# A change to a kernel

A Trainium2 kernel in raw Bass. Each change is traced through the code before it is run; then its result is given, and at the end why.

## The inputs

From the reference program:

~~~python
kernel_name = 'mk_xattn_ffn_d2_seqx_r4_22eaa5'
~~~

The reference program's inputs, by name, type and shape:

~~~text
x: float32 [4, 1024, 256]
ctx_1024: float32 [4, 77, 256]
mask_1x1xSxS2_fk1: float32 [1, 1, 1024, 77]
mask_Bx1xSxS2_bk1: bool [4, 1, 1024, 77]
L0_xattn_wq_w: float32 [256, 256]
L0_xattn_wq_b: float32 [256]
L0_xattn_wk_w: float32 [256, 256]
L0_xattn_wk_b: float32 [256]
L0_xattn_wv_w: float32 [256, 256]
L0_xattn_wv_b: float32 [256]
L0_xattn_wo_w: float32 [256, 256]
L0_xattn_wo_b: float32 [256]
L0_ffn_router: float32 [256, 8]
L0_ffn_experts_gate: float32 [8, 256, 128]
L0_ffn_experts_up: float32 [8, 256, 128]
L0_ffn_experts_down: float32 [8, 128, 256]
L0_ffn_shared_gate: float32 [256, 256]
L0_ffn_shared_up: float32 [256, 256]
L0_ffn_shared_down: float32 [256, 256]
L1_xattn_Wq: float32 [256, 256]
L1_xattn_bq: float32 [256]
L1_xattn_Wk: float32 [256, 256]
L1_xattn_bk: float32 [256]
L1_xattn_Wv: float32 [256, 256]
L1_xattn_bv: float32 [256]
L1_xattn_Wo: float32 [256, 256]
L1_xattn_bo: float32 [256]
L1_ffn_ln1_g: float32 [256]
L1_ffn_ln1_b: float32 [256]
L1_ffn_w1: float32 [1024, 256]
L1_ffn_b1: float32 [1024]
L1_ffn_ln2_g: float32 [1024]
L1_ffn_ln2_b: float32 [1024]
L1_ffn_w2: float32 [256, 1024]
L1_ffn_b2: float32 [256]
~~~

## The kernel

This version passes the check below. Parts that the changes do not touch are left out, as marked.

~~~python
from contextlib import ExitStack
import numpy as np
import concourse.bass as bass
from concourse import mybir
F32 = mybir.dt.float32
F32R = mybir.dt.float32r
BF16 = mybir.dt.bfloat16
U8 = mybir.dt.uint8
ALU = mybir.AluOpType
ACT = mybir.ActivationFunctionType
AX = mybir.AxisListType
P = 128
B, SQ, D = 4, 1024, 256
SK = 77
HEADS, DH = 16, 16
G = D // P
HG = HEADS // G
T = B * SQ // P
TB = SQ // P
CK = -(-HG * SK // P)
LASTK = HG * SK - (CK - 1) * P
QH = P // 4
PAIRS = HG // 2
ROWS_OF_HEADS = P // QH
HQ = HG // ROWS_OF_HEADS
NE, TOPK, DE, DS = 8, 2, 128, 256
CH = NE + DS // P
# ... lines 28 to 33 stand in the diff
TURNS = 3
TOKENS = T * P
REGION = TOKENS
HALF = GW // 2
NH = TOPK * TOKENS // HALF + NE
NQ = NH // 2
# ... lines 40 to 46 stand in the diff
READY = 2
XT = T - 10
OFFSETS = (0, TB, 2 * TB, XT, T)
MLP_ROWS = ("g1", "c1", "b1", "g2", "c2", "b2")
EPS = 1e-5
# ... lines 52 to 55 left out
def piece(t, width):
    return bass.ds(t * width, width)
def hold(dve, sem, value, spare):
    dve.wait_ge(sem, value)
    dve.memset(spare, 0.0)
def count(eng, sem, n):
    if n > 0:
        eng.wait_ge(sem, n)
# ... lines 64 to 66 left out
def run_steps(eng, step, lead, lag=0):
    first, last = lag, T - lead
# ... lines 69 to 88 left out
def factors(dve, sb, tiles, v, y, n, s_y, s_f, to=("rs", "nm")):
# ... lines 90 to 115 left out
def offset_x(pool, sb, part):
    first, behind = OFFSETS[part:part + 2]
    own = sb["b2"][:].rearrange("p (a d) -> p a d", a=1).broadcast_to([P, behind - first, D])
    pool.dma_start(sb["x"][:, first:behind, :], own, accum_op=ALU.add).then_inc(sb["biased"][part], 16)
# ... lines 120 to 152 left out
def mixed_rows(dram, a, first, n):
    at = 1 + a * TOKENS + first * P
# ... lines 155 to 160 left out
def keys_phase(nc, dram, sb):
    with ExitStack() as ctx:
        sem = lambda n: taken(ctx, nc, sb, n + sb["tag"])
        sbt = lambda n, s, d=F32: ctx.enter_context(nc.sbuf_tensor(n + sb["tag"], s, d))
        s_c, s_masks = sem("const_step"), sem("masks")
        s_bn, s_var, s_y, s_f = (sem(n) for n in ("tile_stats", "variance", "inv_root", "factor_step"))
        st = sbt("tile_st", [P, TB, 6])
        vr, yr = sbt("var", [P, TB]), sbt("root", [P, TB])
        s_kt, s_kc, s_rep, s_v, s_vb, s_m, s_bvb, s_bo = (sem(n) for n in (
# ... lines 170 to 183 left out
        def _(sp):
            sp.dma_start(sb["ctx"][:], drows(dram["ctx"])).then_inc(sb["att_in"][0], 16)
            sp.dma_start(sb["aw"][0][:], drows(dram["aw"][0])).then_inc(sb["att_in"][0], 16)
            for b in range(B):
                if b == 1:
                    sp.wait_ge(sb["att_in"][0], 16 * 4)
# ... lines 190 to 198 left out
        def _(pool):
# ... lines 200 to 205 left out
            pool.affine_select(out=sb["hm8"][:], in_=sb["hm8"][:], compare_op=ALU.is_ge, fill=0.0,
                               base=0, pattern=[[-DH, HG]], channel_multiplier=1).then_inc(s_c, 1)
            pool.affine_select(out=sb["kmask"][:], in_=sb["kmask"][:], compare_op=ALU.is_ge, fill=0.0,
                               base=0, pattern=[[P, CK], [-SK, HG]], channel_multiplier=1).then_inc(s_c, 1)
            pool.wait_ge(s_c, 7)
            pool.affine_select(out=sb["hm8"][:], in_=sb["hm8"][:], compare_op=ALU.is_ge, fill=0.0,
                               base=DH - 1, pattern=[[DH, HG]], channel_multiplier=-1).then_inc(s_c, 1)
            pool.affine_select(out=sb["kmask"][:], in_=sb["kmask"][:], compare_op=ALU.is_ge, fill=0.0,
                               base=SK - 1, pattern=[[-P, CK], [SK, HG]], channel_multiplier=-1).then_inc(s_c, 1)
# ... lines 215 to 220 left out
            for c in range(CK):
                h = 2 * first_pair(c)
                own = sb["kmask"][:, c, h:h + 4].rearrange("p (h a) -> p h a", a=1).broadcast_to([P, 4, DH])
                pool.tensor_copy(sb["sel"][:, c, :].rearrange("p (h d) -> p h d", d=DH), own).then_inc(s_masks, 1)
            pool.affine_select(out=sb["ident"][:], in_=sb["ident"][:], compare_op=ALU.not_equal, fill=1.0,
                               base=0, pattern=[[-1, P]], channel_multiplier=1)
            pool.affine_select(out=sb["lower"][:], in_=sb["lower"][:], compare_op=ALU.is_ge, fill=0.0,
# ... lines 228 to 236 stand in the diff
            pool.affine_select(out=sb["tri"][:], in_=sb["tri"][:], compare_op=ALU.is_ge, fill=0.0,
                               base=-1, pattern=[[1, P]], channel_multiplier=-1)
        @block.scalar
        def _(act):
            for n in range(2):
                done = sb["att_in"][n]
                act.dma_start(sb["bqkv"][n][:], dram["bqkv"][n].rearrange("p (a g) -> p a g", g=G)).then_inc(done, 16)
                act.dma_start(sb["bo"][n][:], dram["bo"][n].broadcast_to([P, D])).then_inc(done, 16)
                if n == 0:
                    act.dma_start(sb["mask"][:], drows(dram["m0"])).then_inc(sb["m0_in"], 16)
            act.preload_act_table_set("natural_log_exp_and_others")
            arrived(act)
            for b in range(B):
# ... lines 250 to 252 left out
                act.activation(rep[b % 2][:, :, 0:HG * SK].rearrange("p g (a n) -> p g a n", n=SK),
                               c.broadcast_to([P, G, HG, SK]), ACT.Copy)
# ... lines 255 to 258 left out
        def _(dve):
# ... lines 260 to 273 left out
            for k in range(G):
                last = dve.tensor_scalar(bvb[:, k, :], sb["ones"][:], bqkv[:, 2, k:k + 1], None, ALU.mult)
            last.then_inc(s_bvb, 1)
# ... lines 277 to 279 left out
            dve.wait_ge(sb["m0_in"], 16)
# ... lines 281 to 284 left out
            for t in range(TB):
                last = dve.bn_stats(st[:, t, :], sb["x"][:, t, :])
            last.then_inc(s_bn, 1)
            values(2)
            dve.wait_ge(s_bn, 1)
            for t in range(TB):
                last = dve.bn_aggr(sb["mv"][:, t, :], st[:, t, :])
            last.then_inc(s_bn, 1)
# ... lines 293 to 323 left out
def raw_part(sb, n):
    return sb["rep"][n // 2][:, (n % 2) * PIECE:(n % 2 + 1) * PIECE].rearrange("p (k d) -> p k d", d=D)
def raw_piece(dram, n):
    if n < CH:
        return dram["gu"][:, n * D:(n + 1) * D].rearrange("(k p) d -> p k d", p=P)
    c = 2 * (n - CH)
    return dram["dn"][c * P:(c + 2) * P, :].rearrange("(c p) d -> p c d", p=P)
def attention_phase(nc, dram, sb, layer):
    tag = sb["tag"]
    spent, sb["spent"] = sb["spent"] if layer else [], [] if layer else sb["spent"]
    with ExitStack() as ctx:
        sem = lambda n: taken(ctx, nc, sb, n + tag)
        sbt = lambda n, s, d=F32: ctx.enter_context(nc.sbuf_tensor(n + tag, s, d))
# ... lines 337 to 341 left out
        if layer == 1:
            (x_normed, x_step, rows_ok, x_max, x_unit, x_inverse, x_round, x_diag) = (sem(n) for n in (
                "x_normed", "x_step", "rows_ok", "x_max", "x_unit", "x_inverse", "x_round", "x_diag"))
            first_joined = sem("first_joined")
# ... lines 346 to 368 left out
        joined = sem("joined")
        if layer == 1:
            s_m, s_abs, s_tot, s_q, s_clip, y_in = (sem(n) for n in (
                "first_step", "abs_sums", "abs_total", "quant_step", "clipped", "y_in"))
            head_turned, head_copied, w_rounded = (sem(n) for n in ("head_turned", "head_copied", "w_rounded"))
            s_scaled = sem("scaled")
# ... lines 375 to 384 left out
        X, K, V, sel, MV = sb["x"], sb["K"], sb["V"], sb["sel"], sb["mv"]
# ... lines 386 to 388 left out
        if layer == 0:
# ... lines 390 to 393 left out
            (first_normed, first_turned, first_high, first_low, router_split) = (sem(n) for n in (
# ... lines 395 to 419 left out
        rounds = [[(h + r, h) for h in range(PAIRS)] for r in range(2)]
        @block.sync
        def _(sp):
            if layer == 0:
                rows = lambda ap: ap.rearrange("(k p) n -> p k n", p=P)
# ... lines 425 to 444 stand in the diff
                    sp.dma_start(yb[a], mixed_rows(dram, a, TB, TB)).then_inc(y_in, 16)
                for name in ("w1", "w2"):
                    sp.dma_start(sb[name][:], rows(dram[name])).then_inc(sb["w_in"], 16)
                for name in MLP_ROWS:
                    sp.dma_start(sb[name][:], dram[name].broadcast_to(list(sb[name].shape))).then_inc(sb["mlp_in"], 16)
        @block.gpsimd
        def _(pool):
# ... lines 452 to 455 left out
            def shift(t, u):
                pool.wait_ge(maxed, t + 1)
                heads = sm[u][:].rearrange("p (h k) -> p h k", k=SK)
                pool.tensor_tensor(heads, heads,
                                   mx[u][:].rearrange("p (h a) -> p h a", a=1).broadcast_to([P, HEADS, SK]),
                                   ALU.subtract).then_inc(shifted, 1)
            def bias(t):
                pool.wait_ge(normed, t + 1)
                pool.tensor_tensor(X[:, t, :], X[:, t, :], bo[:], ALU.add).then_inc(biased, 1)
            def residue(n):
                pool.wait_ge(sb["split_high"], n + 1)
                pool.tensor_tensor(weight_piece(sb, 1, n), raw_part(sb, n % RAW),
                                   weight_piece(sb, 0, n).bitcast(F32), ALU.subtract).then_inc(sb["split_low"], 1)
            def join(n, a):
# ... lines 470 to 474 left out
                pool.tensor_tensor(X[:, own, :], X[:, own, :], yb[a][:, 2 * n:2 * (n + 1), :], ALU.add).then_inc(joined, 1)
            def second_pair():
                own = X[:, AHEAD:ST, :]
                pool.wait_ge(sb["y_in"][1], 16 * (ST - AHEAD + 1))
                pool.tensor_tensor(own, own, sb["sx"][0][:, AHEAD:ST, 0:D], ALU.add).then_inc(first_joined, 1)
# ... lines 480 to 490 left out
            def rows_of(t):
                if t == ROWS[0]:
                    pool.wait_ge(sb["mlp_in"], 16 * len(MLP_ROWS))
# ... lines 494 to 510 left out
            def behind(t):
# ... lines 512 to 516 left out
                if t in offset_at:
                    part = offset_at.index(t)
                    if part == 0:
                        pool.wait_ge(sb["mlp_in"], 16 * len(MLP_ROWS))
# ... lines 521 to 566 left out
        def _(pe):
# ... lines 568 to 605 left out
            def weigh(t, u):
                count(pe, o_norm, t)
                for g in range(G):
                    pe.wait_ge(pt_sb, J * t + g + 2)
                    for r in range(2):
                        for what in range(2):
                            for c, h in rounds[r]:
                                own = slice(h * QH, (h + 1) * QH)
                                of = slice((h - first_pair(c)) * QH, (h - first_pair(c) + 1) * QH)
                                left = sel[:, c, of] if what else V[:, t // TB, g, c, of]
                                at = what * D + g * P
# ... lines 617 to 634 left out
            def head_turn():
                pe.wait_ge(masked, T)
                pe.wait_ge(x_round, 2)
                for n in range(2):
                    for k in range(G):
                        at = n * D + k * P
# ... lines 641 to 695 left out
        def _(act):
# ... lines 697 to 707 left out
            def q_out(t, u):
                act.wait_ge(q_ps, t + 1)
                count(act, scored, t - 1)
                for g in range(G):
                    last = act.activation(q[u][:, g * P:(g + 1) * P], asked(g), ACT.Identity,
                                          bias=bqkv[:, 0, g:g + 1])
                last.then_inc(q_sb, 1)
# ... lines 715 to 733 left out
            def round_weights(n):
                act.wait_ge(sb["raw_in"][n % RAW], 16 * (n // RAW + 1))
                act.activation(weight_piece(sb, 0, n), raw_part(sb, n % RAW), ACT.Copy).then_inc(sb["split_high"], 1)
            def step(t, u, has):
# ... lines 738 to 744 left out
                if layer == 0 and 0 <= t - SPLIT_FROM < PIECES:
# ... lines 746 to 754 left out
                if has(3):
                    xt_out(t + 3, 1 - u)
                if has(1):
                    exp(t + 1, 1 - u)
# ... lines 759 to 766 stand in the diff
            def high_first(j):
                act.wait_ge(first_turned, j + 1)
                act.activation(sb["xh_first"][opening(j)], turned_bank(j), ACT.Copy).then_inc(first_high, 1)
            def with_weights(t, u, has):
# ... lines 771 to 776 left out
                if layer == 1:
# ... lines 778 to 781 left out
                    if t in ABS:
                        n, half = ABS.index(t) // 2, halves[ABS.index(t) % 2]
                        act.wait_ge(sb["w_in"], 2 * 16)
# ... lines 785 to 795 left out
        def _(dve):
# ... lines 797 to 806 left out
            def largest(t, u):
                dve.wait_ge(masked, t + 1)
                dve.tensor_reduce(mx[u][:], sm[u][:].rearrange("p (h k) -> p h k", k=SK),
                                  AX.X, ALU.max).then_inc(maxed, 1)
# ... lines 811 to 820 left out
            def add(t):
                dve.wait_ge(projected, t + 1)
                dve.wait_ge(biased, t + 1)
                dve.tensor_tensor(X[:, t, :], pA[:, 0:D], X[:, t, :], ALU.add).then_inc(added, 1)
            def stats(t, u):
                dve.wait_ge(added, t + 1)
                dve.bn_stats(st[u][:], X[:, t, :]).then_inc(stated, 1)
# ... lines 828 to 835 left out
            def early_stats(t):
# ... lines 837 to 845 left out
                for n in ahead(t):
                    dve.bn_stats(early[:, n, :], X[:, n, :]).then_inc(early_st, 1)
# ... lines 848 to 886 left out
            def split_router():
                dve.wait_ge(sb["moe_in"], 16)
# ... lines 889 to 894 left out
            def low_first(j):
                dve.wait_ge(first_high, j + 1)
                dve.tensor_tensor(sb["xl_first"][opening(j)], turned_bank(j), sb["xh_first"][opening(j)].bitcast(F32),
                                  ALU.subtract).then_inc(first_low, 1)
# ... lines 899 to 929 left out
def moe_phase(nc, dram, sb):
    tag = sb["tag"]
    spent, sb["spent"] = sb["spent"], []
    with ExitStack() as ctx:
        sem = lambda n: taken(ctx, nc, sb, n + tag)
        sbt = lambda n, s, d=F32: ctx.enter_context(nc.sbuf_tensor(n + tag, s, d))
        pst = lambda n, s, d=F32: ctx.enter_context(nc.psum_tensor(n + tag, s, d))
        (variances, roots, factor_step, const_ok, normed, xt_ps, xh_ok, xl_ok, l_ps, r_chain, dist, exped, sel_ok,
         place_ps, pos_rd, placed, gu_ps, silued, h_ok, hh_ok, hl_ok, dn_ps, added, tb, table_ok) = (sem(n) for n in (
# ... lines 939 to 941 left out
        (q_turned, q_high, q_low, q_meta, m_step, q_wg, q_gated, q_silued, q_mixed, q_hh, q_hl, q_down, q_out,
         ys_free, rows_free) = (sem(n) for n in (
             "q_turned", "q_high", "q_low", "q_meta", "m_step", "q_wg", "q_gated", "q_silued", "q_mixed",
             "q_hh", "q_hl", "q_down", "q_out", "ys_free", "rows_free"))
        l_sb, lt_ps, s_bvb, s_bo, s_kt, s_kc, s_rep, s_v, s_vb, joined, s_bn, s_var, s_y, s_f = (sem(n) for n in (
# ... lines 947 to 949 left out
        loaded = [sem(f"loaded{u}") for u in range(2)]
# ... lines 951 to 956 left out
        lg = sbt("lg", [P, GW])
        xh, xl = ([sb[n + "_first"], sbt(n + "_second", [P, G, GW], F32R)] for n in ("xh", "xl"))
        sg, hf = pair("sg", [P, GW]), pair("hf", [P, GW])
        hh, hl = pair("hh", [P, GW], F32R), pair("hl", [P, GW], F32R)
        lt, rank, ds_, ex, en = (sbt(n, [P, ST, NE]) for n in ("lt", "rank", "ds", "ex", "en"))
        top, sums = sbt("top", [P, ST]), sbt("sums", [P, 2, ST])
        gt, eq = sbt("gt", [P, ST, NE, NE]), sbt("eq", [P, ST, NE, NE])
        chosen = sbt("chosen", [P, TOPK, ST, NE])
        selb = pair("selb", [P, ST + 1, NE])
# ... lines 966 to 972 stand in the diff
        owner, offset = sbt("owner", [P, NH]), sbt("offset", [P, NH])
        tab_row, tab_w = (sbt(n, [P, NH], mybir.dt.int32) for n in ("tab_row", "tab_w"))
        sx = sb["sx"]
        mt = pair("mt", [P, ST, 2, NE])
        spill, aside = sbt("spill", [P, 2, ST]), pair("aside", [P, ST])
        cfd = sbt("cfd", [P, NQ * ST * 2])
        qidx = sbt("qidx", [P, NQ * ST], mybir.dt.uint32)
        with nc.sbuf_tensor("rows_third" + tag, [P, ST, ROW], F32) as third:
            rows = [*sx, third]
# ... lines 982 to 988 left out
        pGU = [pst(f"pGU{i}", [P, 2, GW]) for i in range(2)]
# ... lines 990 to 993 left out
        last, other = (NQ - 1) % 2, NQ % 2
        bK = pGU[other]
        bV = (pGU[last][:].rearrange("p a n -> p (a n)"), pD[:].rearrange("p j d -> p (j d)"))
# ... lines 997 to 999 left out
        X = sb["x"][:].rearrange("p t d -> p (t d)")
# ... lines 1001 to 1004 left out
        totals = pL[:, 4 * ST * NE:4 * ST * NE + NE]
        per_tile = lambda ap: ap.rearrange("p (j a) -> p j a", a=1).broadcast_to([P, ST, NE])
        per_expert = lambda ap, n: ap.rearrange("p (a e) -> p a e", a=1).broadcast_to([P, n, NE])
        per_half = lambda ap: ap.rearrange("p (n a) -> p n a", a=1).broadcast_to([P, NH, NE])
        def three(pe, out, ah, al, bh, bl, first, last):
            pe.matmul(out, ah, bh, start=first, stop=False)
            pe.matmul(out, ah, bl, start=False, stop=False)
            return pe.matmul(out, al, bh, start=False, stop=last)
        @block.sync
        def _(sp):
            sp.sem_inc(rows_free, THIRDS * ST)
            for g in range(NG):
                for j in range(ST):
                    sp.wait_ge(moved[g % THIRDS][j], 16 * TOPK * (g // THIRDS + 1))
                    sp.sem_inc(rows_free, 1)
            sp.wait_ge(table_ok, 1)
            for q in range(NQ):
                if q >= 2:
                    sp.wait_ge(q_turned, 2 * (q - 1))
                    sp.wait_ge(q_meta, q - 1)
                for half in range(2):
                    n, to = 2 * q + half, sx[q % 2][:, half * (ST // 2):(half + 1) * (ST // 2), :]
                    at = sp.value_load(tab_row[0:1, n:n + 1], min_val=0, max_val=NE * REGION - HALF)
                    sp.dma_start(to, dram["slots"][bass.ds(at, HALF), :].rearrange("(p j) d -> p j d", j=ST // 2)
                                 ).then_inc(loaded[q % 2], 16)
            sp.wait_ge(q_turned, 2 * NQ)
            sp.wait_ge(q_meta, NQ)
            for u in range(2):
                sp.wait_ge(out_moved[u], 16 * ST * ((NQ + 1 - u) // 2))
            for a in range(TOPK):
                sp.dma_start(sx[a][:, 0:AHEAD, 0:D], mixed_rows(dram, a, 0, AHEAD)).then_inc(sb["y_in"][0], 16)
            sp.dma_start(sx[0][:, AHEAD:ST, 0:D], mixed_rows(dram, 0, AHEAD, ST - AHEAD)).then_inc(sb["y_in"][1], 16)
            for n in range(ST - AHEAD):
                sp.dma_start(rep[n][:, ST * D:(ST + 1) * D].rearrange("p (j d) -> p j d", d=D),
                             mixed_rows(dram, 1, AHEAD + n, 1)).then_inc(sb["y_in"][1], 16)
            for a in range(TOPK):
                sp.dma_start(ys[a], mixed_rows(dram, a, ST, ST)).then_inc(sb["y_in"][2], 16)
        @block.gpsimd
# ... lines 1043 to 1049 stand in the diff
                    for a in range(TOPK):
                        at = (g * TOPK + a) * ST + j
                        pool.indirect_dma_start(dram["slots"][:], bass.IndirectOffsetOnAxis(idx[:, at:at + 1], 0),
                                                rows[g % THIRDS][:, j, :], None).then_inc(moved[g % THIRDS][j], 16)
            for q in range(NQ):
                pool.wait_ge(q_out, q + 2)
                for j in range(ST):
                    at = q * ST + j
                    pool.indirect_dma_start(dram["mixed"][:], bass.IndirectOffsetOnAxis(qidx[:, at:at + 1], 0),
# ... lines 1059 to 1063 left out
        def _(pe):
# ... lines 1065 to 1099 left out
            def gate_up(s, u, c, a):
# ... lines 1101 to 1103 left out
                at = a * P
# ... lines 1105 to 1111 left out
            def down(s, c):
                n = 2 * s + c
                pe.wait_ge(hl_ok, n + 3)
                if c == 0:
                    pe.wait_ge(added, s + 1)
# ... lines 1117 to 1138 left out
            pe.wait_ge(sb["split_low"], PIECES)
            gate_up(0, 0, 0, 0)
            route_back(0)
            for s in range(NG - 1):
                group(s, s % 2)
            gate_up(NG - 1, 1, 0, 1)
            gate_up(NG - 1, 1, 1, 0)
            find(NG - 1, 1, True)
            gate_up(NG - 1, 1, 1, 1)
            keep_busy(pe, sb, pX, 4)
            down(NG - 1, 0)
            keep_busy(pe, sb, pX, 10)
# ... lines 1151 to 1157 stand in the diff
                pe.wait_ge(loaded[u], 32 * (h + 1))
                pe.wait_ge(q_low, 2 * q + 1)
                for k in range(G):
                    for j in range(ST):
                        mm = pe.transpose(bX[k][:, j * P:(j + 1) * P], sx[u][:, j, k * P:(k + 1) * P], sb["ident"][:])
                    mm.then_inc(q_turned, 1)
            def quad_gate_up(q, u):
# ... lines 1165 to 1167 left out
                for half in range(2):
                    own = slice(half * HALF, (half + 1) * HALF)
                    for a in range(2):
                        for k in range(G):
                            at = k * D + a * P
                            mm = three(pe, pGU[u][:, a, own], wb[u][:, half, at:at + P],
                                       wb[u][:, half, G * D + at:G * D + at + P],
                                       xh[u][:, k, own], xl[u][:, k, own], k == 0, k == G - 1)
                mm.then_inc(q_gated, 1)
            def quad_down(q, u):
                pe.wait_ge(q_hl, q + 3)
                pe.wait_ge(q_out, q + 1)
                for j in range(ST):
                    if j % 2 == 0:
                        n = 2 * q + j // 2
                        at = pe.value_load(tab_w[0:1, n:n + 1], min_val=0, max_val=(NE - 1) * WC)
# ... lines 1184 to 1226 left out
        def _(act):
# ... lines 1228 to 1231 left out
            def norm(g, j):
# ... lines 1233 to 1236 left out
                act.activation(rows[g % THIRDS][:, j, 0:D], X[:, piece(t, D)], ACT.Identity, scale=RS[:, bass.ds(t, 1)],
                               bias=NM[:, bass.ds(t, 1)]).then_inc(normed, 1)
# ... lines 1239 to 1293 left out
            def gate_up_weights(q, u):
                act.wait_ge(q_gated, q + 1)
                for half in range(2):
                    n = 2 * q + half
                    at = act.value_load(tab_w[0:1, n:n + 1], min_val=0, max_val=(NE - 1) * WC)
                    last = act.activation(wb[u][:, half, :], flat_w[:, bass.ds(at, 2 * G * D)], ACT.Copy)
                last.then_inc(q_wg, 1)
# ... lines 1301 to 1326 left out
        def _(dve):
# ... lines 1328 to 1331 left out
            dve.sem_inc(added, 1)
            dve.sem_inc(q_low, 1)
            dve.sem_inc(q_mixed, 2)
            dve.sem_inc(q_hl, 2)
            dve.sem_inc(q_out, 1)
# ... lines 1337 to 1342 stand in the diff
            dve.wait_ge(const_ok, 1)
            dve.tensor_scalar(base[:], nth[:, 0:NE], float(REGION), None, ALU.mult)
            def x_low(g, u, j):
                dve.wait_ge(xh_ok, ST * g + j + 1)
                own = slice(j * P, (j + 1) * P)
                dve.tensor_tensor(xl[u][:, :, own], pX[:, 0:D].rearrange("p (k n) -> p k n", k=G),
                                  f32(xh[u][:, :, own]), ALU.subtract).then_inc(xl_ok, 1)
            R = 17
            bcast = lambda ap, n: ap.rearrange("p (a j) e -> p a (j e)", a=1).broadcast_to([P, n, ST * NE])
            def compare(g):
# ... lines 1353 to 1356 left out
                dve.tensor_reduce(top[:], lt[:], AX.X, ALU.max).then_inc(r_chain, 1)
                mine = lt[:].rearrange("p j (e a) -> p j e a", a=1).broadcast_to([P, ST, NE, NE])
                other = lt[:].rearrange("p j (a e) -> p j a e", a=1).broadcast_to([P, ST, NE, NE])
                dve.tensor_tensor(eq[:], other, mine, ALU.is_equal).then_inc(r_chain, 1)
                dve.tensor_tensor(gt[:], other, mine, ALU.is_gt).then_inc(r_chain, 1)
            def choose(g, u):
                r = R * g
                dve.wait_ge(r_chain, r + 3)
                dve.scalar_tensor_tensor(ds_[:], lt[:], -1.0, per_tile(top[:]), ALU.add, ALU.subtract).then_inc(dist, 1)
# ... lines 1366 to 1371 left out
                dve.tensor_reduce(rank[:], gt[:], AX.X, ALU.add).then_inc(r_chain, 1)
                dve.wait_ge(r_chain, r + 7)
                dve.tensor_scalar(selb[u][:, 0:ST, :], rank[:], float(TOPK), None, ALU.is_lt).then_inc(r_chain, 1)
# ... lines 1375 to 1377 left out
                for a in range(TOPK):
                    last = dve.tensor_scalar(chosen[:, a, :, :], rank[:], float(a), None, ALU.is_equal)
                last.then_inc(r_chain, 1)
            def describe(g):
# ... lines 1382 to 1386 left out
                dve.scalar_tensor_tensor(rows[g % THIRDS][:, :, D + NE:ROW], rank[:], float(TOKENS),
                                         per_tile(tok[:, bass.ds(ST * g, ST)]), ALU.mult, ALU.add).then_inc(r_chain, 1)
            def shares(g):
                r = R * g
                dve.wait_ge(r_chain, r + 11)
                dve.tensor_reduce(sums[:, 0, :], ex[:], AX.X, ALU.add).then_inc(r_chain, 1)
# ... lines 1393 to 1400 left out
            def addresses(g):
# ... lines 1402 to 1404 left out
                for a in range(TOPK):
                    last = dve.tensor_tensor(chosen[:, a, :, :], chosen[:, a, :, :], posb[:], ALU.mult)
                last.then_inc(r_chain, 1)
                dve.wait_ge(r_chain, r + 16)
                dve.tensor_reduce(place[:], chosen[:].rearrange("p a j e -> p (a j) e"), AX.X, ALU.add).then_inc(r_chain, 1)
                dve.wait_ge(r_chain, r + 17)
                dve.tensor_copy(idx[:, bass.ds(g * (TOPK * ST), TOPK * ST)], place[:]).then_inc(placed, 1)
# ... lines 1412 to 1416 left out
            def low(s, c):
# ... lines 1418 to 1420 left out
                dve.tensor_tensor(hl[c][:], hf[c][:], f32(hh[c][:]), ALU.subtract).then_inc(hl_ok, 1)
            def add(s):
                dve.wait_ge(dn_ps, 2 * s + 4)
                xs = X[:, bass.ds(s * (ST * D), ST * D)]
                dve.tensor_tensor(xs, pD[:].rearrange("p j d -> p (j d)"), xs, ALU.add).then_inc(added, 1)
# ... lines 1426 to 1440 left out
                add(s)
            for s in range(NG - 1):
                group(s, s % 2)
            compare(NG - 1)
            choose(NG - 1, 1)
            describe(NG - 1)
            shares(NG - 1)
            places(NG - 1)
            addresses(NG - 1)
            product(NG - 1, 0)
            low(NG - 1, 0)
            dve.wait_ge(sb["att_in"][1], 16 * 4)
            for k in range(G):
                last = dve.tensor_scalar(bvb[k], sb["ones"][:], bqkv[:, 2, k:k + 1], None, ALU.mult)
            last.then_inc(s_bvb, 1)
            def table(steps):
                for n, one in enumerate(steps):
                    one().then_inc(tb, 1)
                    dve.wait_ge(tb, n + 1)
            table([
                lambda: dve.tensor_scalar(room[:], totals, HALF / 2 - 0.5, 1.0 / HALF, ALU.add, ALU.mult),
                lambda: dve.tensor_scalar(room[:], room[:], MAGIC, None, ALU.add),
# ... lines 1463 to 1468 stand in the diff
                lambda: dve.tensor_tensor(oneh[:].rearrange("p (n e) -> p n e", e=NE), per_half(owner[:]),
                                          per_expert(nth[:, 0:NE], NH), ALU.is_equal),
                lambda: dve.tensor_tensor(later[:], oneh[:].rearrange("p (n e) -> p n e", e=NE),
                                          per_expert(starts[:], NH), ALU.mult),
                lambda: dve.tensor_reduce(offset[:], later[:], AX.X, ALU.add),
                lambda: dve.tensor_tensor(offset[:], nth[:], offset[:], ALU.subtract),
                lambda: dve.tensor_scalar(offset[:], offset[:], float(REGION // HALF - 1), float(HALF), ALU.min, ALU.mult),
                lambda: dve.scalar_tensor_tensor(tab_row[:], owner[:], float(REGION), offset[:], ALU.mult, ALU.add)])
            dve.tensor_scalar(tab_w[:], owner[:], float(WC), None, ALU.mult).then_inc(table_ok, 1)
# ... lines 1478 to 1493 stand in the diff
                dve.wait_ge(m_step, 4 * q + 3)
                to = of.rearrange("p (j m) -> p j m", m=2)[:, :, 1]
                dve.scalar_tensor_tensor(aside[u][:], to, 0.0, spill[:, u, :], ALU.is_equal, ALU.mult).then_inc(m_step, 1)
                dve.wait_ge(m_step, 4 * q + 4)
                dve.tensor_tensor(qidx[:, bass.ds(q * ST, ST)], to, aside[u][:], ALU.add).then_inc(q_meta, 1)
# ... lines 1499 to 1502 left out
            def quad_hl(q, u):
                dve.wait_ge(q_hh, q + 1)
                dve.wait_ge(q_down, q + 1)
                dve.tensor_tensor(hl[u][:], hf[u][:], f32(hh[u][:]), ALU.subtract).then_inc(q_hl, 1)
            def quad_out(q, u):
                dve.wait_ge(q_down, q + 3)
                dve.wait_ge(ys_free, q + 1)
                own = cfd[:, bass.ds(q * (ST * 2), ST * 2)].rearrange("p (j m) -> p j m", m=2)[:, :, 0:1]
                dve.tensor_tensor(ys[u][:], pD[:], own.broadcast_to([P, ST, D]), ALU.mult).then_inc(q_out, 1)
# ... lines 1512 to 1548 left out
            for a in range(TOPK):
                if a > 0:
                    dve.wait_ge(joined, a)
                dve.tensor_tensor(sb["x"][:, first, :], sb["x"][:, first, :], sx[a][:, first, 0:D], ALU.add).then_inc(joined, 1)
            dve.wait_ge(joined, TOPK)
            for t in range(AHEAD):
                last = dve.bn_stats(st[:, t, :], sb["x"][:, t, :])
            last.then_inc(s_bn, 1)
            dve.wait_ge(s_bn, 1)
            for t in range(AHEAD):
                last = dve.bn_aggr(sb["mv"][:, t, :], st[:, t, :])
            last.then_inc(s_bn, 1)
# ... lines 1561 to 1563 left out
def mlp_phase(nc, dram, sb):
    with ExitStack() as ctx:
        sem = lambda n: ctx.enter_context(nc.semaphore(n + "_m"))
        sbt = lambda n, s, d=F32: ctx.enter_context(nc.sbuf_tensor(n + "_m", s, d))
        pst = lambda n, s, d=F32: ctx.enter_context(nc.psum_tensor(n + "_m", s, d))
        (factor_step, x_normed, x_step, x_max, x_unit, x_inverse, diag_ok, qx_ok, qat_ps, qat_sb,
         up_ps, gelu_ok, mean_ok, squared, var_ok, rooted, centred, affine, hmax_ok, hs1_ok, hs_ok, qh_ok, qct_ps, qct_sb,
         down_ps, y_ok, half_ok) = (sem(n) for n in (
# ... lines 1572 to 1574 left out
        stored = sb["stored"]
        ha, sa, dg = sb["ha"], sb["sa"], sb["dg"]
        last = slice(T - ST, T)
        vr, powers = sbt("var", [P, ST]), sbt("powers", [P, ST])
        own = range(XT, T)
# ... lines 1580 to 1648 left out
        def _(pe):
# ... lines 1650 to 1659 left out
            def offset(t, u):
# ... lines 1661 to 1744 left out
        def _(dve):
# ... lines 1746 to 1755 left out
            def largest_h(t, u):
                dve.wait_ge(affine, t + 1)
                dve.tensor_reduce(col(sc[u], 0), hn[u][:], AX.X, ALU.max, apply_absolute_value=True).then_inc(hmax_ok, 1)
# ... lines 1759 to 1796 left out
def build(nc, dram):
    with ExitStack() as ctx:
        sb = {"spent": []}
        dram["slots"] = nc.dram_tensor("slots", (NE * REGION, ROW), F32).ap()
        dram["mixed"] = nc.dram_tensor("mixed", (1 + TOPK * TOKENS + 2 * GW, D), F32).ap()
        def keep(name, shape, dt=F32):
            sb[name] = ctx.enter_context(nc.sbuf_tensor(name, shape, dt))
        keep("x", [P, T, D])
        keep("mv", [P, T, 2])
        keep("rs", [P, T])
        keep("nm", [P, T])
        keep("ident", [P, P])
        keep("ones", [P, P])
        keep("hm8", [P, HG])
        keep("hmask", [P, HQ])
        keep("kmask", [P, CK, HG])
        keep("sel", [P, CK, P // 2])
        keep("lower", [P, NE, NE])
# ... lines 1815 to 1825 stand in the diff
        sb["moved"] = [[ctx.enter_context(nc.semaphore(f"moved{u}_{j}")) for j in range(ST)] for u in range(THIRDS)]
        sb["out_moved"] = [ctx.enter_context(nc.semaphore(f"out_moved{n}")) for n in range(2)]
        sb["got"] = [[ctx.enter_context(nc.semaphore(f"got{a}_{b}")) for b in range(B)] for a in range(TOPK)]
        sb["att_in"] = [ctx.enter_context(nc.semaphore(f"att_in{n}")) for n in range(2)]
        sb["biased"] = [ctx.enter_context(nc.semaphore(f"biased{n}")) for n in range(len(OFFSETS) - 1)]
# ... lines 1831 to 1835 left out
        def attention(layer):
            with ExitStack() as att:
# ... lines 1838 to 1843 left out
                else:
                    sb["K"], sb["V"] = sb["K1"], sb["V1"]
# ... lines 1846 to 1851 left out
        sb["sx"] = [ctx.enter_context(nc.sbuf_tensor(f"sx{i}", [P, ST, ROW], F32)) for i in range(2)]
# ... lines 1853 to 1879 left out
def kernel(**inputs):
# ... lines 1881 to 1883 left out
    keep = {
# ... lines 1885 to 1905 left out
    arrays, dram = {}, {}
    for name, v in keep.items():
        arrays[name + "_in"] = np.ascontiguousarray(v)
        dram[name] = nc.dram_tensor(name + "_in", v.shape, mybir.dt.from_np(v.dtype), kind="ExternalInput").ap()
    dram["out"] = nc.dram_tensor("out_x", (B, SQ, D), F32, kind="ExternalOutput").ap()
    for name in ("aw", "bqkv", "bo"):
        dram[name] = [dram[name + "0"], dram[name + "1"]]
    build(nc, dram)
    return run_bass_kernel_spmd(nc, [arrays], core_ids=[0]).results[0]["out_x"]
~~~

## The check

Each version is built for the chip and then run in the instruction-level simulator with its race detector on. The run must end, and the outputs must be finite and agree with the reference within bounds. A version can fail by a data race, a semaphore race, a deadlock, NaN or inf, wrong values, a read of memory that it has not written, or a refusal by the build. The simulator fills memory that was never written with NaN and refuses most reads of bytes that still belong to an earlier tile. The race detector takes semaphore waits and drains, with what follows from them, as order. Queue order serves between TensorE's matmuls and transposes, except in the row-tile case below; on another engine it does not order a compute instruction's write after an earlier compute instruction's read, whatever the distance. It also counts as data races, when nothing orders them, two engines on one PSUM bank and 32-partition quadrant, reads included; two matmuls from different row tiles of one tiling mode into one bank and quadrant; and two Pool instructions in which different Q7 cores both read or both write the same 16 partitions, the cores being counted from each operand's start partition. A wait on an engine's compute instruction covers its earlier compute instructions. Most reads of SBUF or PSUM bytes last written under another tensor's name are refused, padding included.

## Change 1, to the kernel above

~~~diff
--- before.py
+++ after.py
@@ -28,6 +28,7 @@
 ST = 4
 AHEAD = 2
 THIRDS = 3
+FINISH = 6
 NG = T // ST
 GW = ST * P
 ROW = D + 2 * NE
@@ -40,7 +41,6 @@
 WC = 2 * G * D + 2 * D
 PIECE, RAW, SPLIT_FROM = 512, 4, 8
 PIECES = CH + CH // 2
-ZEROINGS = 16
 HID = 1024
 KH = HID // P
 QUAD = 4
@@ -228,9 +228,9 @@
                                base=-1, pattern=[[1, NE], [-1, NE]], channel_multiplier=0)
             pool.wait_ge(s_masks, 1)
             keys_of(pool, 1)
-            pool.memset(sb["sx"][0][:], 0.0).then_inc(sb["zeros_ok"], 1)
             pool.memset(sb["tri"][:], 1.0).then_inc(s_c, 1)
             pool.iota(sb["tok_i"][:], pattern=[[P, T]], base=1, channel_multiplier=1)
+            pool.iota(sb["row_i"][:], pattern=[[1, ST // 2]], base=0, channel_multiplier=ST // 2)
             pool.iota(sb["nth_i"][:], pattern=[[1, NH]], base=0, channel_multiplier=0)
             pool.iota(sb["spill_i"][:], pattern=[[GW, 2], [1, ST]], base=1 + TOPK * TOKENS, channel_multiplier=ST)
             pool.wait_ge(s_c, 11)
@@ -425,20 +425,10 @@
                 sp.dma_start(sb["rt"][:], rows(dram["rt"])).then_inc(sb["moe_in"], 16)
                 sp.dma_start(sb["aw"][1][:], rows(dram["aw"][1])).then_inc(sb["att_in"][1], 16)
                 sp.dma_start(sb["m1"][:], rows(dram["m1"])).then_inc(sb["att_in"][1], 16)
-                sp.wait_ge(sb["zeros_ok"], 1)
-                blocks = NE * REGION // GW // ZEROINGS
-                for n in range(max(ZEROINGS, PIECES)):
-                    if n < PIECES:
-                        if n >= RAW:
-                            sp.wait_ge(sb["split_low"], n - RAW + 1)
-                        sp.dma_start(raw_part(sb, n % RAW), raw_piece(dram, n)).then_inc(sb["raw_in"][n % RAW], 16)
-                    if n < ZEROINGS:
-                        sp.wait_ge(added, n + 1)
-                        sp.dma_start(dram["slots"][n * blocks * GW:(n + 1) * blocks * GW, :]
-                                     .rearrange("(n p j) d -> p n (j d)", p=P, j=ST),
-                                     sb["sx"][0][:].rearrange("p (a j) d -> p a (j d)", a=1).broadcast_to([P, blocks, ST * ROW])
-                                     ).then_inc(sb["zeroed"], 16)
-                sp.wait_ge(sb["zeroed"], 16 * ZEROINGS)
+                for n in range(PIECES):
+                    if n >= RAW:
+                        sp.wait_ge(sb["split_low"], n - RAW + 1)
+                    sp.dma_start(raw_part(sb, n % RAW), raw_piece(dram, n)).then_inc(sb["raw_in"][n % RAW], 16)
             else:
                 rows = lambda ap: ap.rearrange("(k p) n -> p k n", p=P)
                 for a in range(TOPK):
@@ -759,8 +749,6 @@
                 if has(4):
                     norm(t + 4, u)
             def norm_first(j):
-                if j == 0:
-                    act.wait_ge(sb["zeroed"], 16 * ZEROINGS)
                 act.wait_ge(factor_step, 4 * turned_by(j, moe_norm))
                 act.activation(sb["sx"][0][:, j, 0:D], X[:, j, :], ACT.Identity, scale=sb["rs"][:, j:j + 1],
                                bias=sb["nm"][:, j:j + 1]).then_inc(first_normed, 1)
@@ -966,7 +954,11 @@
         posb = sbt("posb", [P, ST, NE])
         place = sbt("place", [P, TOPK * ST])
         idx = sbt("idx", [P, NG * TOPK * ST], mybir.dt.uint32)
-        tok, nth = sbt("tok", [P, T]), sbt("nth", [P, NH])
+        tok, nth, nth_row = sbt("tok", [P, T]), sbt("nth", [P, NH]), sbt("nth_row", [P, ST // 2])
+        finish, left, within = sbt("finish", [P, NE]), sbt("left", [P, NH]), sbt("within", [P, NH, ST // 2])
+        valid_step, valid_ok = sem("valid_step"), sem("valid_ok")
+        kept = sb["K1"][:].rearrange("p b g n -> p (b g n)")[:, 0:NH * (ST // 2) * NE].bitcast(mybir.dt.int32).rearrange(
+            "p (n j e) -> p n j e", j=ST // 2, e=NE)
         base = sbt("base", [P, NE])
         room, ends, starts = (sbt(n, [P, NE]) for n in ("room", "ends", "starts"))
         later, oneh = sbt("later", [P, NH, NE]), sbt("oneh", [P, NH * NE])
@@ -1043,7 +1035,6 @@
         def _(pool):
             clear_spent(pool, spent)
             pool.sem_inc(ys_free, 2)
-            pool.wait_ge(sb["zeroed"], 16 * ZEROINGS)
             for g in range(NG):
                 pool.wait_ge(placed, g + 1)
                 for j in range(ST):
@@ -1151,7 +1142,7 @@
             down(NG - 1, 1)
             keep_busy(pe, sb, pX, 14)
             pe.wait_ge(pos_rd, NG + 1)
-            pe.wait_ge(tb, 1)
+            pe.wait_ge(tb, FINISH)
             pe.wait_ge(h_ok, 2 * NG + 2)
             pe.wait_ge(added, NG + 1)
             def quad_turn(q, h, u):
@@ -1337,6 +1328,7 @@
             variance(dve, sb, slice(T - ST, T), vr[:], variances)
             dve.tensor_copy(tok[:], sb["tok_i"][:])
             dve.tensor_copy(spill[:], sb["spill_i"][:])
+            dve.tensor_copy(nth_row[:], sb["row_i"][:])
             dve.tensor_copy(nth[:], sb["nth_i"][:]).then_inc(const_ok, 1)
             factors(dve, sb, slice(T - ST, T), vr[:], yr[:], 0, roots, factor_step)
             dve.memset(selb[0][:, ST, :], 0.0)
@@ -1463,6 +1455,7 @@
                 lambda: dve.tensor_scalar(room[:], room[:], -MAGIC, None, ALU.add),
                 lambda: dve.tensor_tensor_scan(ends[:], sb["ones"][:, 0:NE], room[:], 0.0, ALU.mult, ALU.add),
                 lambda: dve.tensor_tensor(starts[:], ends[:], room[:], ALU.subtract),
+                lambda: dve.scalar_tensor_tensor(finish[:], starts[:], float(HALF), totals, ALU.mult, ALU.add),
                 lambda: dve.tensor_tensor(later[:], per_half(nth[:]), per_expert(ends[:], NH), ALU.is_ge),
                 lambda: dve.tensor_reduce(owner[:], later[:], AX.X, ALU.add),
                 lambda: dve.tensor_scalar(owner[:], owner[:], float(NE - 1), None, ALU.min),
@@ -1478,16 +1471,36 @@
             product(NG - 1, 1)
             low(NG - 1, 1)
             add(NG - 1)
+            def valid():
+                of_expert = oneh[:].rearrange("p (n e) -> p n e", e=NE)
+                dve.tensor_tensor(later[:], of_expert, per_expert(finish[:], NH), ALU.mult).then_inc(valid_step, 1)
+                dve.wait_ge(valid_step, 1)
+                dve.tensor_reduce(left[:], later[:], AX.X, ALU.add).then_inc(valid_step, 1)
+                dve.wait_ge(valid_step, 2)
+                dve.scalar_tensor_tensor(left[:], nth[:], -float(HALF), left[:], ALU.mult, ALU.add).then_inc(valid_step, 1)
+                dve.wait_ge(valid_step, 3)
+                dve.tensor_tensor(within[:], left[:].rearrange("p (n a) -> p n a", a=1).broadcast_to([P, NH, ST // 2]),
+                                  nth_row[:].rearrange("p (a j) -> p a j", a=1).broadcast_to([P, NH, ST // 2]),
+                                  ALU.is_gt).then_inc(valid_step, 1)
+                dve.wait_ge(valid_step, 4)
+                for j in range(ST // 2):
+                    last = dve.scalar_tensor_tensor(kept[:, :, j, :], of_expert, -1.0,
+                                                    within[:, :, j:j + 1].broadcast_to([P, NH, NE]), ALU.mult, ALU.mult)
+                last.then_inc(valid_ok, 1)
+            valid()
             def quad_low(q, u, k):
                 dve.wait_ge(q_high, 2 * q + k + 1)
                 dve.tensor_tensor(xl[u][:, k, :], bX[k][:], f32(xh[u][:, k, :]), ALU.subtract).then_inc(q_low, 1)
             def meta(q, h, u):
                 dve.wait_ge(loaded[u], 32 * (h + 1))
+                if q == 0:
+                    dve.wait_ge(valid_ok, 1)
                 for half in range(2):
                     n, j = 2 * q + half, slice(half * (ST // 2), (half + 1) * (ST // 2))
-                    own = oneh[:, n * NE:(n + 1) * NE].rearrange("p (a b e) -> p a b e", a=1, b=1).broadcast_to([P, ST // 2, 2, NE])
-                    dve.tensor_tensor(mt[u][:, j, :, :], sx[u][:, j, D:ROW].rearrange("p j (m e) -> p j m e", e=NE), own,
-                                      ALU.mult).then_inc(m_step, 1)
+                    own = kept[:, n, :, :].rearrange("p j (a e) -> p j a e", a=1).broadcast_to([P, ST // 2, 2, NE])
+                    dve.tensor_tensor(mt[u][:, j, :, :].bitcast(mybir.dt.int32),
+                                      sx[u][:, j, D:ROW].rearrange("p j (m e) -> p j m e", e=NE).bitcast(mybir.dt.int32), own,
+                                      ALU.bitwise_and).then_inc(m_step, 1)
                 dve.wait_ge(m_step, 4 * q + 2)
                 of = cfd[:, bass.ds(q * (ST * 2), ST * 2)]
                 dve.tensor_reduce(of.rearrange("p (j m) -> p j m", m=2), mt[u][:], AX.X, ALU.add).then_inc(m_step, 1)
@@ -1815,11 +1828,12 @@
         keep("tri", [P, P])
         keep("tok_i", [P, T], mybir.dt.int32)
         keep("nth_i", [P, NH], mybir.dt.int32)
+        keep("row_i", [P, ST // 2], mybir.dt.int32)
         keep("spill_i", [P, 2, ST], mybir.dt.int32)
         keep("ctx", [P, G, B * SK])
         keep("m1", [P, T, SK], U8)
         keep("wsi", [P, 2])
-        for name in ("m0_in", "moe_in", "mlp_in", "w_in", "zeros_ok", "zeroed", "split_high", "split_low", "stored", "first_up"):
+        for name in ("m0_in", "moe_in", "mlp_in", "w_in", "split_high", "split_low", "stored", "first_up"):
             sb[name] = ctx.enter_context(nc.semaphore(name))
         sb["x_in"] = [ctx.enter_context(nc.semaphore(f"x_in{b}")) for b in range(B)]
         sb["raw_in"] = [ctx.enter_context(nc.semaphore(f"raw_in{n}")) for n in range(RAW)]
~~~

### Trace

**Step 1. The hunks.**
- Constants: `FINISH = 6` added, `ZEROINGS` removed.
- keys_phase, Pool: the memset of `sx[0]` with its `zeros_ok` increment goes; an iota into `row_i` comes.
- attention layer 0, SP: the zeroing DMAs into `slots` go, with the `zeros_ok`, `added` and `zeroed` waits; the raw weight loads remain, paced by `split_low`.
- attention layer 0, ACT: `norm_first` loses its `zeroed` wait.
- moe: new `nth_row`, `finish`, `left`, `within`, semaphores `valid_step` and `valid_ok`, and `kept`, an int32 view of `K1`.
- moe, Pool: the `zeroed` wait goes before the scatters.
- moe, PE: `tb` is awaited to 6 instead of 1.
- moe, DVE: a copy of `row_i`, a `finish` step in the table, `valid()`, and a `bitwise_and` in `meta`.
- build: `row_i` kept, two semaphores dropped.

**Step 2. The removed semaphores.** `zeros_ok` had its increment in Pool and its wait in SP; both go. `zeroed` had increments in SP and waits in SP, ACT and Pool; all go. No printed wait remains on either name, so these removals strand no printed wait.

**Step 3. Raw loads without the pacing.** Loads 0 to 3 go to `rep[0]`, `rep[0]`, `rep[1]`, `rep[1]`. Load 4 waits `split_low >= 1`, which Pool posts after `residue(0)` has read raw part 0; the last load, n = 14 (CH = 10, PIECES = 15), waits 11. Each `raw_in[n % RAW]` therefore has one DMA in flight. Could loads 0 to 3 overwrite `rep` while an earlier reader still reads it? Previously load 0 went to `rep[0]` after `zeros_ok`. Any earlier reader of `rep[0]` and the end of the block lie in unprinted lines. This order cannot be settled from the printed text; it stays as a small risk.

**Step 4. `sx[0]` without memset.** `norm_first` writes columns 0:D for its tiles. Before a row is scattered, columns D+NE:ROW come from `describe`; the weight columns' write in `shares` is partly left out. The former zeroing DMAs were the only printed readers of the memset bytes, so ACT has no printed reader to wait for.

**Step 5. `row_i` and `nth_row`.** The iota gives 2p + j as int32 [P, 2]. Pool's later work and the phase change separate it from moe. DVE copies it before `nth`, whose `const_ok` increment is awaited by `dve.wait_ge(const_ok, 1)`; that wait covers the earlier copy. A half is loaded as `"(p j) d -> p j d", j=ST // 2`, so row 2p + j is the number wanted.

**Step 6. The table and FINISH.** The steps number: three on `room` (1 to 3), `ends` 4, `starts` 5, `finish` 6. `finish` reads `starts` in SBUF and `totals` in PSUM, one PSUM tensor input, legal for VectorE by the Trainium skill's PSUM page. Its input `starts` is awaited at 5. PE now waits for 6, so it cannot touch the bank of `totals` during the new read. DVE reaches 6 after `low(NG - 1, 0)`, whose matmuls PE has issued before that wait; `down(NG - 1, 1)` is also before it and needs `low(NG - 1, 1)`, which follows the table on DVE without needing later PE work. No cycle appears.

**Step 7. The arithmetic of `valid`.** TOKENS = 4096, HALF = 256, NH = 40. For half n of expert e, `left` = starts·256 + total − n·256. With starts = 3 and total = 300: n = 3 gives 300, all 256 rows valid; n = 4 gives 44, rows 0 to 43 valid. For n past all ends, owner is clamped to 7 and `left` is at most 0, so none is valid. This assumes expert places start at 0; the place lines are partly left out, though `tri` has base −1, a strict triangle, which agrees.

**Step 8. Order inside `valid`.** `later` was last read by the `offset` reduce, awaited through `tb`. Each of the four `valid_step` values is awaited before the next reader, including the in-place `left`. Both writes of `kept` precede the increment of `valid_ok`, which `meta(0)` awaits. Shapes are [P, 40, 8] for the `kept` writes and [P, 2, 2, 8] in `meta`. The product −1·onehot·within gives −1 or 0, converted to int32 all ones or zero.

**Step 9. The AND in `meta`.** The vector operands page says bitwise operations run in raw-bit mode on the 32-bit lane. All three operands are int32 views, in SBUF, starting on partition 0. NaN AND 0 is 0, so both reduced sums are 0 for invalid rows; `to` is then 0 and `aside` supplies the spill address. Multiplying would have kept the NaN; this form does not.

**Step 10. Is `kept` overwritten before the last `meta`?** It needs 40·2·8 = 640 words of `K1`, less than its 1,232 in all. Layer 1's keys are written there during moe, in lines left out. If Pool writes them after its scatter loop, `pool.wait_ge(q_out, q + 2)` at q = 19 covers `quad_out(19)` and DVE's earlier `meta(19)`. If DVE writes after `meta(19)`, its `m_step` wait at 4q + 2 has covered the reads. An earlier writer would race or spoil `kept`, but none is printed.

**Step 11. NaN features.** Unwritten rows of `slots` now load as NaN into `sx[q % 2]`. Does NaN reach a valid token? `pe.transpose` moves rows to columns. If it were summed as an ordinary product with `ident`, one NaN row would spoil the whole output; the Trainium skill gives a transpose mode whose output is uncast, but does not say how NaN behaves. As a pure move, NaN stays in its token's column. Gate and up use `xh` and `xl` as moving data, so columns stay apart; the printed subtractions are elementwise; in the down product each token has its own output partition.

**Step 12. NaN at the end.** `quad_out` multiplies `pD` by coefficient 0, so invalid rows of `ys` remain NaN. They scatter to rows from 1 + 8192 upward. `mixed_rows` starts at `1 + a * TOKENS + first * P` and reads at most through row 8192, so the spill is never read. The outputs stay finite if the transpose is a move.

**Step 13. Space.** The additions are about 530 bytes per partition before padding; the total cannot be formed.

**Step 14. Weighing.** The riskiest new access is the load of unwritten `slots` rows. Metadata is closed by `ALU.bitwise_and`, and the features by the spill address in `aside`. Remaining doubts rank: NaN through the transpose or a refusal of unwritten DRAM, then the unseen writer of `K1`, then early raw loads into `rep`. No printed line yields a failure; a pass is the forecast.

Verdict before the run: it passes the check (chance of passing: 66 in 100).

### Result

The version produced NaN or inf.

~~~text
NonfiniteError: slots has 58208 nan elements, 83.59375%
~~~

## Trying a fix

The count and percentage give 69632 elements, HALF·ROW = 256·272: one SP load from `dram["slots"]`. 58208/272 is 214 NaN rows, leaving 42 written. Removing the `zeroed` DMAs left every row beyond an expert's count unwritten; `bitwise_and` and `aside` act only after the load that is refused. Unused halves, clamped to the last expert, have the same flaw. A repair must give every loaded row a value without restoring the whole zeroing. Once `totals` are known, SP can write 256 zero rows at each expert's end, and unused halves can be clamped to the last such block. `REGION` needs HALF more rows, so that a full expert's block stays clear of the next expert. `eq`, likely spent after the last `choose`, supplies zeros.

~~~diff
--- before.py
+++ after.py
@@ -29,5 +29,5 @@
 AHEAD = 2
 THIRDS = 3
-FINISH = 6
+FINISH = 7
 NG = T // ST
 GW = ST * P
@@ -35,5 +35,5 @@
 TURNS = 3
 TOKENS = T * P
-REGION = TOKENS
+REGION = TOKENS + GW // 2
 HALF = GW // 2
 NH = TOPK * TOKENS // HALF + NE
@@ -961,4 +961,5 @@
             "p (n j e) -> p n j e", j=ST // 2, e=NE)
         base = sbt("base", [P, NE])
+        tail, tail_row = sbt("tail", [P, NE]), sbt("tail_row", [P, NE], mybir.dt.int32)
         room, ends, starts = (sbt(n, [P, NE]) for n in ("room", "ends", "starts"))
         later, oneh = sbt("later", [P, NH, NE]), sbt("oneh", [P, NH * NE])
@@ -1011,4 +1012,12 @@
                     sp.sem_inc(rows_free, 1)
             sp.wait_ge(table_ok, 1)
+            cleared = sb["raw_in"][RAW - 1]
+            zeros = eq[:].rearrange("p j e f -> p (j e f)")[:, 0:ROW // 2].rearrange(
+                "p (a d) -> p a d", a=1).broadcast_to([P, ST, ROW // 2])
+            for e in range(NE):
+                at = sp.value_load(tail_row[0:1, e:e + 1], min_val=0, max_val=NE * REGION - HALF)
+                sp.dma_start(dram["slots"][bass.ds(at, HALF), :].rearrange("(p j) (a d) -> p (j a) d", j=ST // 2, a=2),
+                             zeros).then_inc(cleared, 16)
+                sp.wait_ge(cleared, 16 * (len(range(RAW - 1, PIECES, RAW)) + e + 1))
             for q in range(NQ):
                 if q >= 2:
@@ -1456,4 +1465,5 @@
                 lambda: dve.tensor_tensor_scan(ends[:], sb["ones"][:, 0:NE], room[:], 0.0, ALU.mult, ALU.add),
                 lambda: dve.tensor_tensor(starts[:], ends[:], room[:], ALU.subtract),
+                lambda: dve.scalar_tensor_tensor(tail[:], nth[:, 0:NE], float(REGION), totals, ALU.mult, ALU.add),
                 lambda: dve.scalar_tensor_tensor(finish[:], starts[:], float(HALF), totals, ALU.mult, ALU.add),
                 lambda: dve.tensor_tensor(later[:], per_half(nth[:]), per_expert(ends[:], NH), ALU.is_ge),
@@ -1467,5 +1477,8 @@
                 lambda: dve.tensor_tensor(offset[:], nth[:], offset[:], ALU.subtract),
                 lambda: dve.tensor_scalar(offset[:], offset[:], float(REGION // HALF - 1), float(HALF), ALU.min, ALU.mult),
-                lambda: dve.scalar_tensor_tensor(tab_row[:], owner[:], float(REGION), offset[:], ALU.mult, ALU.add)])
+                lambda: dve.scalar_tensor_tensor(offset[:], owner[:], float(REGION), offset[:], ALU.mult, ALU.add),
+                lambda: dve.tensor_scalar(tab_row[:], offset[:], tail[:, NE - 1:NE], None, ALU.min)])
+            dve.memset(eq[:], 0.0)
+            dve.tensor_copy(tail_row[:], tail[:])
             dve.tensor_scalar(tab_w[:], owner[:], float(WC), None, ALU.mult).then_inc(table_ok, 1)
             product(NG - 1, 1)
~~~

Each loaded row is now scattered or zeroed. SP has awaited every scatter before the zero writes, and awaits each write before loading; `raw_in[3]` stands at 48 after loads 3, 7 and 11. `FINISH` 7 still covers both reads of `totals`. The two tiles add 64 bytes per partition before padding. The remaining risks are left-out uses of `REGION` or `eq`, the dynamic destination, and an unseen `K1` writer overtaking `kept`. A pass is more likely than not. Chance of passing: 70 in 100.

The patched version passed the check.

The run confirms the cause and the patch, though not on a chip. It cures the fault: every row that a load covers is written first. Waiting on `cleared` after each of the eight writes is more order than their disjoint rows need; one wait before the first load would serve. The patched table reads `totals` three times, at steps 1, 6 and 7, not twice; PE's wait for 7 covers all three. That `eq` is spent by then, and that no left-out line depends on the old `REGION`, were guesses at left-out lines. The mask in `kept` now meets only zeros in the rows it clears.

## Why change 1 failed

The rule comes from the check: most reads of unwritten memory fail at the read, as SP's DMA did here, whatever DVE masks later. Before the change the zeroing DMAs wrote all of `slots`, and Pool's `zeroed` wait put them ahead of the scatters.

On a chip (not run) the rows would hold leftover bits. The printed code masks their metadata and sends them to spill rows; whether a NaN does harm in the PE transpose is unsettled.

The trace in hindsight. Step 11 held the fault and went past it: "Unwritten rows of `slots` now load as NaN into `sx[q % 2]`." It asked only whether NaN reaches a valid token. That assumed that an unwritten row may be read so long as the result is discarded. Step 2 closed the removed `zeroed` by matching waits to increments, without asking which bytes the zeroing wrote for the later loads. Step 14 named "a refusal of unwritten DRAM" as a doubt and still said "No printed line yields a failure", which is false.

The printed code was enough: Step 7's own example leaves rows 44 to 255 of a half without a token, the load takes all HALF rows, and no other printed line writes them.

The doubts in Steps 3 and 10 did not come true in the run: the earlier raw loads and `kept` in `K1` both remain in the patched version, and the race detector raised nothing.

To carry over. When a change removes the fill of a buffer, compare the bytes that each later read covers, a DMA load's included, with the bytes still written before it; under this check most reads of an unwritten byte fail at once, whatever a later mask does.
